# A change to a kernel

A Trainium2 kernel in raw Bass. Each change is traced through the code before it is run; then its result is given, and at the end why.

## The inputs

From the reference program:

~~~python
kernel_name = 'mk_adj_ffn_d4_adj_r2_c92a9f'
~~~

The reference program's inputs, by name, type and shape:

~~~text
x: float32 [2048, 128]
adj: int32 [2048, 2048]
L0_gnn_W: float32 [128, 128]
L0_gnn_b: float32 [128]
L0_ffn_W_in: float32 [128, 644]
L0_ffn_conv_w: float32 [384, 4]
L0_ffn_conv_b: float32 [384]
L0_ffn_dt_bias: float32 [4]
L0_ffn_A_log: float32 [4]
L0_ffn_D: float32 [4]
L0_ffn_norm_w: float32 [256]
L0_ffn_W_out: float32 [256, 128]
L0_ffn_W_lin: float32 [128, 128]
L0_ffn_b_lin: float32 [128]
L1_gnn_W1: float32 [128, 128]
L1_gnn_b1: float32 [128]
L1_gnn_W2: float32 [128, 128]
L1_gnn_b2: float32 [128]
L1_gnn_W3: float32 [128, 128]
L1_gnn_b3: float32 [128]
L1_gnn_a: float32 [2, 128]
L1_ffn_Wg: float32 [128, 8]
L1_ffn_bg: float32 [8]
L1_ffn_W1: float32 [8, 128, 256]
L1_ffn_b1: float32 [8, 256]
L1_ffn_W2: float32 [8, 256, 128]
L1_ffn_b2: float32 [8, 128]
L2_gnn_Wq: float32 [128, 128]
L2_gnn_Wk: float32 [128, 128]
L2_ffn_attention_mask: float32 [8, 1, 1, 2048]
L2_ffn_wr: float32 [128, 1]
L2_ffn_br: float32 [1]
L2_ffn_w1: float32 [128, 512]
L2_ffn_b1: float32 [512]
L2_ffn_w2: float32 [512, 128]
L2_ffn_b2: float32 [128]
L3_gnn_W: float32 [128, 128]
L3_gnn_a: float32 [256, 1]
L3_ffn_Wt: float32 [512, 128]
L3_ffn_bt: float32 [512]
L3_ffn_sl_cvx: float32 [512, 8]
L3_ffn_of_cvx: float32 [512, 8]
L3_ffn_sl_ccv: float32 [512, 8]
L3_ffn_of_ccv: float32 [512, 8]
L3_ffn_alpha: float32 [512]
L3_ffn_Wc: float32 [128, 512]
L3_ffn_bc: float32 [512]
L3_ffn_Wg: float32 [128, 512]
L3_ffn_bg: float32 [512]
L3_ffn_Wd: float32 [512, 128]
L3_ffn_bd: float32 [128]
~~~

## The kernel

This version passes the check below. Parts that the changes do not touch are left out, as marked.

~~~python
import numpy as np
import concourse.bass as bass
from concourse import mybir
from contextlib import ExitStack
F32 = mybir.dt.float32
BF16 = mybir.dt.bfloat16
I32 = mybir.dt.int32
ALU = mybir.AluOpType
ACT = mybir.ActivationFunctionType
AX = mybir.AxisListType.X
P = 128
N = 2048
D = 128
T = N // P
BLK = 512
NB = N // BLK
EPS = 1e-5
DEBUG = 0
LAYERS = 8
DIN, DST, KC, NH, HD = 256, 64, 4, 4, 64
XB = DIN + DST
E1, H1 = 8, 256
HT1 = E1 * H1 // P
H2 = 512
KSEL = N // 2 - 1
FF, PP = 512, 8
FT = FF // P
NEG = -1e30
FILL = -3.0e38
def build(nc, ins, out, dbg):
    with ExitStack() as ctx:
        def sb(name, shape, dt=F32):
            return ctx.enter_context(nc.sbuf_tensor(name, shape, dt))
        def sem(name):
            return ctx.enter_context(nc.semaphore(name))
        ps = ctx.enter_context(nc.psum_tensor("ps", [P, 8, BLK], F32))
        ps_wide = ps[:, :, :].rearrange("p (b k) n -> p b (k n)", b=2)
# ... lines 38 to 41 left out
        ident = sb("ident", [P, P])
        identb = sb("identb", [P, P], BF16)
        ones = sb("ones", [P, P])
        upper = sb("upper", [P, P])
        negtri = sb("negtri", [P, P])
        tri = sb("tri", [P, P])
        tric = sb("tric", [P, P])
        selx = sb("selx", [96, 32], BF16)
        seld = sb("seld", [96, 16], BF16)
        dW = sb("dW", [P, D // 2])
        stats = sb("stats", [P, T, 6])
        mv = sb("mv", [P, T, 2])
        lnv = sb("lnv", [P, 4, T])
        deg = sb("deg", [P, T])
        XT = xnT[:, 4:4 + N]
        W = {}
        def weight(name, shape):
            W[name] = sb("w_" + name, shape)
            return W[name]
# ... lines 61 to 77 left out
        AR = 19300
        W2E_AT = AR - HT1 * D
        arena = sb("arena", [P, AR])
        at = [0]
        def lay(*shape, dt=F32, parts=P, fresh=False, to=None):
            if fresh:
                at[0] = 0
            if to is not None:
                at[0] = to
            size = int(np.prod(shape))
            words = size if dt == F32 else (size + 1) // 2
            v = arena[0:parts, at[0]:at[0] + words]
            at[0] += words
            assert at[0] <= AR, at[0]
            if dt != F32:
                v = v.bitcast(dt)[:, 0:size]
            names = "abcd"[:len(shape)]
            if len(shape) > 1:
                v = v.rearrange(f"p ({' '.join(names)}) -> p {' '.join(names)}", **dict(zip(names, shape)))
            return v
# ... lines 98 to 106 left out
        def in_turn(eng, name, s, ins_):
            steps[name] += 1
            ins_.then_inc(s, 1)
            eng.wait_ge(s, steps[name])
        n_w = [0]
        block = ctx.enter_context(nc.Block())
        def bcast(v, n):
            return v.unsqueeze(len(v.shape)).broadcast_to(list(v.shape) + [n])
# ... lines 115 to 123 left out
        CT = lay(N, parts=DST)
        BT = xn[0:DST, :, :].rearrange("p t d -> p (t d)")
        xdt = lay(2, DIN); xdd = lay(2, DIN)
        rowin = lay(2, NH, P)
        EM = lay(2, NH, P)
# ... lines 129 to 136 left out
        DI = lay(NH, P)
# ... lines 138 to 192 left out
        RE = 6
# ... lines 194 to 212 left out
        h2_ps = sem("h2_ps"); h2_ready = sem("h2_ready"); o2_ps = sem("o2_ps"); o2_read = sem("o2_read")
        GF = 32
        NG = D // GF
        xg = lay(NG, N, dt=BF16, parts=3 * GF, fresh=True)
        xp3 = lay(3, N, dt=BF16)
        res = lay(N)
        Rp = lay(2, N, to=NG * N // 2)
        rowp = lay(2, N)
        sa = lay(2, FT)
        AF = [lay(N), lay(N), lay(N, to=0), lay(N)]
        big = mask[:, :, :].rearrange("p t n -> p (t n)").bitcast(F32)
        acc = big[:, 0:FT * N].rearrange("p (f n) -> p f n", f=FT)
        CL = big[:, FT * N:FT * N + N]; G = big[:, FT * N + N:FT * N + 2 * N]
        cvx = big[:, FT * N + 2 * N:FT * N + 3 * N]; ccv = big[:, FT * N + 3 * N:FT * N + 4 * N]
        xp3_ready = sem("xp3_ready"); xg_in = sem("xg_in"); sel_ready = sem("sel_ready")
        even_ps = sem("even_ps"); diff_ps = sem("diff_ps"); odd_ps = sem("odd_ps")
        diff_done = sem("diff_done"); row_done = sem("row_done"); gain_done = sem("gain_done")
        pair_sum = sem("pair_sum"); pair_rise = sem("pair_rise"); pair_acc = sem("pair_acc")
        acc_step = sem("acc_step")
        z_ready = sem("z_ready"); af_ready = sem("af_ready"); af_used = sem("af_used")
        cl_ps = sem("cl_ps"); cl_ready = sem("cl_ready"); gt_ready = sem("gt_ready")
        sa_ready = sem("sa_ready"); fused_ready = sem("fused_ready"); trop_mix = sem("trop_mix"); f_ps = sem("f_ps")
        ld = []
        def load(eng, dst, src):
            ld.append(1)
            eng.dma_start(dst, src).then_inc(w_loaded, 16)
        small_loads = [
            ("W0T", "W0T"), ("win", "win"), ("woutT", "woutT"), ("wlin", "wlin"), ("W1n", "W1n"), ("W2n", "W2n"),
# ... lines 241 to 246 left out
        N_W = len(small_loads) + len(row_loads) + 1 + 4 + 1 + 1
        def dump(sp, q):
            if DEBUG and q < LAYERS:
                sp.wait_ge(x_ready, q + 1)
                sp.dma_start(dbg[q].rearrange("(t p) d -> p t d", p=P), x[:, :, :]).then_inc(dbg_done, 16)
                sp.wait_ge(dbg_done, 16 * (q + 1))
        @block.sync
        def _(sp):
# ... lines 255 to 279 left out
            if LAYERS > 7:
                sp.wait_ge(xp3_ready, 1)
                for g in range(NG):
                    for k in range(3):
                        sp.dma_start(xg[k:3 * (GF - 1) + k + 1:3, g, :], xp3[g * GF:(g + 1) * GF, k, :]).then_inc(xg_in, 16)
            if LAYERS < 8:
                sp.wait_ge(x_ready, LAYERS)
# ... lines 287 to 294 left out
        def _(pool):
            def pin(i):
                in_turn(pool, "pool", pool_step, i)
# ... lines 298 to 316 left out
            pin(pool.affine_select(out=selx[:], in_=selx[:], compare_op=ALU.is_ge, fill=0.0, base=2,
                                   pattern=[[3, GF]], channel_multiplier=-1))
            pool.tensor_tensor(seld[:], selx[:, 0:GF:2], selx[:, 1:GF:2], ALU.subtract).then_inc(sel_ready, 1)
            pool.memset(xnT[:, 0:4], 0.0).then_inc(consts, 1)
            if LAYERS > 1:
# ... lines 322 to 334 left out
            def max_over_tokens(a):
                pool.wait_ge(a["smax_ready"], 1)
                pool.partition_all_reduce(a["S"], a["smax"], P, bass.bass_isa.ReduceOp.max).then_inc(a["S_ready"], 1)
            if LAYERS > 2:
                max_over_tokens(A1)
            if LAYERS > 6:
                max_over_tokens(A3)
            def tropical():
                A3t = acc[:, FT - 1, :]
                def pair(j, slot, first=False):
                    pool.wait_ge(row_done, j + 1)
                    if first:
                        pool.tensor_tensor(A3t, Rp[:, slot, :], rowp[:, slot, :], ALU.add).then_inc(pair_sum, 1)
                        return
                    pool.tensor_tensor(Rp[:, slot, :], Rp[:, slot, :], rowp[:, slot, :], ALU.add).then_inc(pair_sum, 1)
                    pool.wait_ge(gain_done, j)
                    pool.tensor_tensor(A3t, A3t, Rp[:, 1 - slot, :], ALU.add).then_inc(pair_acc, 1)
                    pool.wait_ge(pair_acc, j)
                    pool.wait_ge(pair_sum, j + 1)
                    pool.tensor_tensor(Rp[:, slot, :], Rp[:, slot, :], A3t, ALU.subtract).then_inc(pair_rise, 1)
                pool.wait_ge(acc_step, FT)
                pair(0, 0, first=True)
                pool.wait_ge(pair_sum, 1)
                pool.memset(Rp[:, 0, :], 0.0).then_inc(pair_rise, 1)
                pair(1, 1)
                with pool.Fori(1, D // 4) as i:
                    for s in range(2):
                        pair(i * 2 + s, s)
                pool.wait_ge(gain_done, D // 2)
                pool.tensor_tensor(A3t, A3t, Rp[:, 1, :], ALU.add).then_inc(pair_acc, 1)
                for f in range(FT):
                    pool.wait_ge(trop_mix, f + 1)
                    pool.wait_ge(gt_ready, NB * (f + 1))
                    pin(pool.tensor_tensor(cvx, cvx, CL, ALU.subtract))
                    pin(pool.tensor_tensor(cvx, cvx, G, ALU.mult))
                    pool.tensor_tensor(acc[:, f, :], cvx, CL, ALU.add).then_inc(fused_ready, 1)
            if LAYERS > 7:
                tropical()
        @block.tensor
        def _(pe):
            mm, tr = pe.matmul, pe.transpose
            def norm_transposes(q):
                for t in range(T):
                    pe.wait_ge(xn_ready, T * q + t + 1)
                    i = tr(ps[:, t // 4, (t % 4) * P:(t % 4 + 1) * P], xn[:, t, :], ident[:])
                    if t % 4 == 3:
                        i.then_inc(xnT_ps, 1)
            def tok(t):
                return XT[:, t * P:(t + 1) * P]
# ... lines 384 to 402 left out
            def mamba():
# ... lines 404 to 411 left out
                for c in range(T):
                    if c >= 2:
                        pe.wait_ge(xs_ready, c - 1)
                    for k in range(KC):
                        mm(ps[:, c % 2, 0:XB], xnT[:, 1 + c * P + k:1 + c * P + k + P], wk[:, k, 0:XB], start=(k == 0), stop=False)
                    mm(ps[:, c % 2, 0:XB], ones[0:1, :], W["convb_row"][:], start=False, stop=True).then_inc(xb_ps, 1)
                    if c >= 2:
                        pe.wait_ge(z_read, c - 1)
# ... lines 420 to 438 left out
                def rows(c):
                    pe.wait_ge(rowin_ready, c + 1)
                    if c >= 2:
                        pe.wait_ge(M_ready, c - 1)
                    for h in range(NH):
                        i = tr(ps[:, c % 2, h * P:(h + 1) * P], rowin[:, c % 2, h, :], ident[:])
                    i.then_inc(row_ps, 1)
                    mm(ps[:, 2 + c % 2, 0:P], BT[:, c * P:(c + 1) * P], CT[:, c * P:(c + 1) * P],
                       start=True, stop=True).then_inc(G_ps, 1)
# ... lines 448 to 544 left out
                def up(u):
                    b, e = units[u]
                    for k in range(2):
                        n = 2 * u + k
                        if n >= 4:
                            pe.wait_ge(h1_ready, n - 3)
                        mm(ps[:, n % 4, :], W["w1e"][:, (2 * e + k) * P:(2 * e + k + 1) * P],
                           XT[:, b * BLK:(b + 1) * BLK], start=True, stop=True).then_inc(h1_ps, 1)
# ... lines 553 to 578 left out
            def cosine():
# ... lines 580 to 587 left out
                for b in range(NB):
                    mm(ps[:, b, :], W["wqT"][:], XT[:, b * BLK:(b + 1) * BLK], start=True, stop=True).then_inc(QT_ps, 1)
                pe.wait_ge(QT_ready, NB)
                for t in range(T):
# ... lines 592 to 599 left out
                def score(n):
                    b, jt = items[n]
                    if n >= 2:
                        pe.wait_ge(sc_exp, n - 1)
                    mm(ps[:, n % 2, :], QT[:, jt * P:(jt + 1) * P], KnT[:, b * BLK:(b + 1) * BLK],
                       start=True, stop=True).then_inc(sc_ps, 1)
                def apply(n):
                    b, jt = items[n]
                    pe.wait_ge(p_ready, n + 1)
                    if jt == 0 and b:
                        pe.wait_ge(a2_read, b)
                    for i in range(4):
                        m = mm(ps[:, 2 + i, 0:D + 1], Er[:, n % RE, i * P:(i + 1) * P], xn1[:, jt, :],
                               start=(jt == 0), stop=(jt == T - 1))
                    m.then_inc(p_used, 1)
# ... lines 615 to 622 left out
            def depths():
# ... lines 624 to 634 left out
                HTILES = H2 // P
                def up(b):
                    for k in range(HTILES):
                        n = b * HTILES + k
                        if n >= 4:
                            pe.wait_ge(h2_ready, n - 3)
                        mm(ps[:, n % 4, :], W["w1m"][:, k * P:(k + 1) * P], XT[:, b * BLK:(b + 1) * BLK],
                           start=True, stop=True).then_inc(h2_ps, 1)
                def down(b):
                    pe.wait_ge(h2_ready, (b + 1) * HTILES)
                    for i in range(4):
                        t = 4 * b + i
                        if t >= 4:
                            pe.wait_ge(o2_read, t - 3)
                        for k in range(HTILES):
                            m = mm(ps[:, 4 + t % 4, 0:D], hT2[:, b % 2, k, i * P:(i + 1) * P], W["w2m"][:, k, :],
                                   start=(k == 0), stop=(k == HTILES - 1))
                        m.then_inc(o2_ps, 1)
# ... lines 653 to 659 left out
            if LAYERS > 6:
                attention(A3, 6, W["WVu3"], D + 2)
            def tropical():
                norm_transposes(7)
                pe.wait_ge(xg_in, 16 * 3 * NG)
                pe.wait_ge(sel_ready, 1)
                def spread(bank, sel, g):
                    for b in range(NB):
                        m = mm(ps[:, bank + b, :], sel.broadcast_to([3 * GF, P]), xg[:, g, b * BLK:(b + 1) * BLK],
                               start=True, stop=True)
                    return m
                for g in range(NG):
                    with pe.Fori(0, GF // 2) as i:
                        j = i + g * (GF // 2)
                        pe.wait_ge(acc_step, j * 6 + (FT + 1 - 3))
                        spread(0, selx[:, bass.ds(i * 2, 1)], g).then_inc(even_ps, 1)
                        pe.wait_ge(acc_step, j * 6 + (FT + 1))
                        spread(4, seld[:, bass.ds(i, 1)], g).then_inc(diff_ps, 1)
                        pe.wait_ge(diff_done, j + 1)
                        spread(4, selx[:, bass.ds(i * 2 + 1, 1)], g).then_inc(odd_ps, 1)
                for f in range(FT):
                    for g, w in enumerate(("Wc", "Wg")):
                        if f:
                            pe.wait_ge(cl_ready if g == 0 else gt_ready, NB * f)
                        elif g == 0:
                            pe.wait_ge(acc_step, 3 * D + FT + 1)
                        for b in range(NB):
                            mm(ps[:, 4 * g + b, :], W[w][:, f * P:(f + 1) * P], XT[:, b * BLK:(b + 1) * BLK],
                               start=True, stop=True).then_inc(cl_ps, 1)
                pe.wait_ge(fused_ready, FT)
                pe.wait_ge(cl_ready, NB * FT)
                pe.wait_ge(gt_ready, NB * FT)
                for t in range(T):
                    if t >= 8:
                        pe.wait_ge(x_ready, 7 + t - 7)
                    for f in range(FT):
                        m = mm(ps[:, t % 8, 0:D], acc[:, f, t * P:(t + 1) * P], W["Wd"][:, f, :], start=(f == 0), stop=(f == FT - 1))
                    m.then_inc(f_ps, 1)
# ... lines 698 to 700 left out
        def _(act):
            A = act.activation
            def ain(i):
                in_turn(act, "act", act_step, i)
            for jt in range(4):
                act.dma_start(stage_adj[:, jt, :], ins["adjT"][jt * P:(jt + 1) * P, :]).then_inc(adj_in[jt], 16)
            def norm(q):
                act.wait_ge(var_ready, q + 1)
                A(lnv[:, 1, :], lnv[:, 0, :], ACT.Sqrt).then_inc(sqrt_ready, 1)
                for b in range(NB):
                    act.wait_ge(xnT_ps, NB * q + b + 1)
                    A(XT[:, b * BLK:(b + 1) * BLK], ps[:, b, :], ACT.Copy).then_inc(xnT_ready, 1)
            norm(0)
            def mamba():
# ... lines 715 to 719 left out
                for c in range(T):
                    act.wait_ge(xb_ps, c + 1)
                    A(xs[:, c, :], ps[:, c % 2, 0:XB], ACT.Silu).then_inc(xs_ready, 1)
                    act.wait_ge(z_ps, c + 1)
                    A(small[:, 0, c * NH:(c + 1) * NH], ps[:, 2 + c % 2, DIN:DIN + NH], ACT.Copy).then_inc(dt_read, 1)
                    A(sz[:, c, :], ps[:, 2 + c % 2, 0:DIN], ACT.Silu).then_inc(z_read, 1)
                for g, dst in enumerate((BT, CT)):
                    for b in range(NB):
                        n = g * NB + b
                        act.wait_ge(bcT_ps, n + 1)
                        A(dst[:, b * BLK:(b + 1) * BLK], ps[0:DST, 4 + n % 4, :], ACT.Silu,
                          bias=W["convb_bc"][:, g:g + 1]).then_inc(bcT_ready, 1)
                A(Aneg, W["alog"][:], ACT.Exp).then_inc(alog_exp, 1)
                act.wait_ge(sp_e_ready, 1)
# ... lines 734 to 748 left out
                for c in range(T):
                    ain(A(yscr[:, 0, :], sz[:, c, :], ACT.Square, accum_out=small[:, 11, c:c + 1]))
                A(small[:, 11, T:2 * T], small[:, 11, 0:T], ACT.Copy).then_inc(sq_done, 1)
                act.wait_ge(yrms_var, 1)
                A(small[:, 11, 2 * T:3 * T], small[:, 11, T:2 * T], ACT.Sqrt).then_inc(yrms_sqrt, 1)
                for c in range(T):
                    act.wait_ge(yT_ps, c + 1)
                    if c >= 2:
                        act.wait_ge(mo_ps, c - 1)
                    A(yT[:, c % 2, :, :].rearrange("p k n -> p (k n)"), ps[:, c % 2, 0:2 * P], ACT.Copy).then_inc(yT_ready, 1)
            if LAYERS > 1:
                mamba()
            def attention(a, q):
                norm(q)
                act.wait_ge(a["arg_ready"], 1)
                A(a["ex"].rearrange("p k h t -> p (k h t)"), a["arg"].rearrange("p k h t -> p (k h t)"), ACT.Exp).then_inc(a["ex_ready"], 1)
                for h in range(a["heads"]):
                    for b in range(NB):
                        act.wait_ge(a["row_ps"], h * NB + b + 1)
                        A(a["row"][h][:, b * BLK:(b + 1) * BLK], ps[:, b, :], ACT.Copy).then_inc(a["row_ready"], 1)
            if LAYERS > 2:
                attention(A1, 2)
            def experts():
                norm(3)
                for b in range(NB):
                    act.wait_ge(emT_ps, b + 1)
                    A(emT[:, b * BLK:(b + 1) * BLK], ps[0:E1, b, :], ACT.Copy).then_inc(emT_ready, 1)
                for u in range(NB * E1):
                    e = u % E1
                    if u >= 4:
                        act.wait_ge(o1_ps, (u - 4) + (u - 4) // E1 + 2)
                    for k in range(2):
                        n = 2 * u + k
                        act.wait_ge(h1_ps, n + 1)
                        A(hT1[:, u % 4, k, :], ps[:, n % 4, :], ACT.Gelu, bias=W["b1c"][:, 2 * e + k:2 * e + k + 1]).then_inc(h1_ready, 1)
            if LAYERS > 3:
                experts()
            def cosine():
                norm(4)
                for b in range(NB):
                    act.wait_ge(QT_ps, b + 1)
                    A(QT[:, b * BLK:(b + 1) * BLK], ps[:, b, :], ACT.Copy).then_inc(QT_ready, 1)
                act.wait_ge(norm_sq, 1)
                A(qs[:, 2:4, :], qs[:, 0:2, :], ACT.Sqrt).then_inc(norm_sqrt, 1)
                for b in range(NB):
                    act.wait_ge(KnT_ps, b + 1)
                    A(KnT[:, b * BLK:(b + 1) * BLK], ps[:, b, :], ACT.Copy).then_inc(KnT_ready, 1)
                for n in range(NB * T):
                    jt = n % T
# ... lines 798 to 803 left out
            def depths():
                norm(5)
                for b in range(NB):
                    act.wait_ge(wrow_ps, b + 1)
                    A(wrow[:, b * BLK:(b + 1) * BLK], ps[:, b, :], ACT.Copy).then_inc(wrow_ready, 1)
                for n in range(NB * (H2 // P)):
                    b, k = divmod(n, H2 // P)
                    act.wait_ge(h2_ps, n + 1)
                    if b >= 2 and k == 0:
                        act.wait_ge(o2_ps, 4 * (b - 1))
                    A(hT2[:, b % 2, k, :], ps[:, n % 4, :], ACT.Gelu_apprx_tanh, bias=W["b1m"][:, k:k + 1]).then_inc(h2_ready, 1)
            if LAYERS > 5:
                depths()
            if LAYERS > 6:
                attention(A3, 6)
                act.wait_ge(elu_ready, 1)
                A(elu_m, elu_m, ACT.Exp).then_inc(elu_exp, 1)
            def tropical():
                norm(7)
                A(sa[:, 0, :], W["alpha"][:], ACT.Sigmoid).then_inc(sa_ready, 1)
                LT = FT - 1
                def pair(j, slot, first=False):
                    act.wait_ge(diff_ps, j + 1)
                    if not first:
                        act.wait_ge(pair_acc, j - 1)
                    A(Rp[:, slot, :], ps_wide[:, 1, :], ACT.Relu, bias=dW[:, bass.ds(j, 1)]).then_inc(diff_done, 1)
                    act.wait_ge(odd_ps, j + 1)
                    if not first:
                        act.wait_ge(pair_sum, j - 1)
                    A(rowp[:, slot, :], ps_wide[:, 1, :], ACT.Identity, bias=W["Wt"][:, LT, bass.ds(j * 2 + 1, 1)]).then_inc(row_done, 1)
                def gain(j, slot):
                    act.wait_ge(pair_rise, j + 1)
                    A(Rp[:, slot, :], Rp[:, slot, :], ACT.Relu).then_inc(gain_done, 1)
                pair(0, 0, first=True)
                pair(1, 1, first=True)
                gain(0, 0)
                with act.Fori(1, D // 4) as i:
                    for s in range(2):
                        pair(i * 2 + s, s)
                        gain(i * 2 + (s - 1), 1 - s)
                gain(D // 2 - 1, 1)
                n = 0
                for f in range(FT):
                    if f:
                        act.wait_ge(fused_ready, f)
                    for b in range(NB):
                        act.wait_ge(cl_ps, 8 * f + b + 1)
                        A(CL[:, b * BLK:(b + 1) * BLK], ps[:, b, :], ACT.Gelu, bias=W["bc"][:, f:f + 1]).then_inc(cl_ready, 1)
                    for b in range(NB):
                        act.wait_ge(cl_ps, 8 * f + NB + b + 1)
                        A(G[:, b * BLK:(b + 1) * BLK], ps[:, 4 + b, :], ACT.Sigmoid, bias=W["bgt"][:, f:f + 1]).then_inc(gt_ready, 1)
                    act.wait_ge(z_ready, f + 1)
                    for sl, of in (("slx", "ofx"), ("slc", "ofc")):
                        for p in range(PP):
                            if n >= 4:
                                act.wait_ge(af_used, n - 3)
                            A(AF[n % 4], acc[:, f, :], ACT.Identity, bias=W[of][:, f, p:p + 1],
                              scale=W[sl][:, f, p:p + 1]).then_inc(af_ready, 1)
                            n += 1
# ... lines 863 to 865 left out
        def _(dve):
            V = nc.vector
            def din(i):
                in_turn(dve, "dve", dve_step, i)
            def newton_rsqrt(v, s, r, tmp):
                din(V.reciprocal(r, s))
                din(V.tensor_tensor(tmp, v, r, ALU.mult))
                din(V.tensor_tensor(tmp, tmp, s, ALU.add))
                din(V.tensor_scalar(tmp, tmp, 0.5, None, ALU.mult))
                din(V.reciprocal(r, tmp))
            def norm(q):
                if DEBUG and q:
                    dve.wait_ge(dbg_done, 16 * q)
                for t in range(T):
                    i = V.bn_stats(stats[:, t, :], x[:, t, :])
                din(i)
                for t in range(T):
                    i = V.bn_aggr(mv[:, t, :], stats[:, t, :])
                din(i)
                V.tensor_scalar(lnv[:, 0, :], mv[:, :, 1], EPS, None, ALU.add).then_inc(var_ready, 1)
                dve.wait_ge(sqrt_ready, q + 1)
                newton_rsqrt(lnv[:, 0, :], lnv[:, 1, :], lnv[:, 2, :], lnv[:, 3, :])
                for t in range(T):
                    V.tensor_scalar(xn[:, t, :], x[:, t, :], mv[:, t, 0:1], lnv[:, 2, t:t + 1], ALU.subtract, ALU.mult).then_inc(xn_ready, 1)
            def split3(hi, mid, lo, src):
                din(V.tensor_copy(hi, src))
                din(V.tensor_tensor(src, src, hi, ALU.subtract))
                din(V.tensor_copy(mid, src))
                din(V.tensor_tensor(lo, src, mid, ALU.subtract))
# ... lines 895 to 907 left out
            for t in range(T):
# ... lines 909 to 913 left out
                i = V.scalar_tensor_tensor(x[:, t, :], R0[:, t % 8, :], rdeg[:, t:t + 1], x[:, t, :], ALU.mult, ALU.add)
                i.then_inc(agg_read if t < T - 1 else x_ready, 1)
            dve.wait_ge(x_ready, 1)
            def mamba():
                norm(1)
                dve.wait_ge(cw_loaded, 16)
                V.tensor_tensor(wk, cwb, W["win"][:, DIN + NH:].unsqueeze(1).broadcast_to([P, KC, DIN + 2 * DST]), ALU.mult).then_inc(wk_ready, 1)
                for h in range(NH):
                    i = V.tensor_scalar(DI[:, h, :], ident[:], W["Dh"][:, h:h + 1], None, ALU.mult)
# ... lines 923 to 925 left out
                def h4(u):
                    return u.rearrange("p (c h) -> p c h", h=NH)
# ... lines 928 to 950 left out
                def rowin_of(c):
                    if c >= 2:
                        dve.wait_ge(row_ps, c - 1)
                    for h in range(NH):
                        i = V.tensor_scalar(rowin[:, c % 2, h, :], negtri[:], small[:, 9, c * NH + h:c * NH + h + 1], None, ALU.add)
                    i.then_inc(rowin_ready, 1)
                rowin_of(0)
                def weigh(c):
                    dve.wait_ge(E_ready, c + 1)
                    dve.wait_ge(G_ps, c + 1)
                    V.tensor_tensor(EM[:, c % 2, :, :], EM[:, c % 2, :, :],
                                    ps[:, 2 + c % 2, 0:P].unsqueeze(1).broadcast_to([P, NH, P]), ALU.mult).then_inc(M_ready, 1)
# ... lines 963 to 1022 left out
                def values(h):
                    Fv, XP = a["Fv"], a["XP"][h]
                    for k in range(2):
                        V.tensor_tensor(Fv[:, :, k, 0:dh], VS[:, :, h * dh:(h + 1) * dh], bcast(ex[:, k, h, :], dh), ALU.mult)
                        i = V.tensor_copy(Fv[:, :, k, dh:w1], ex[:, k, h, :].unsqueeze(2))
                    din(i)
                    din(V.tensor_copy(XP[:, :, :, 0, :], Fv))
                    din(V.tensor_tensor(Fv, Fv, XP[:, :, :, 0, :], ALU.subtract))
                    din(V.tensor_copy(XP[:, :, :, 1, :], Fv))
                    V.tensor_tensor(XP[:, :, :, 2, :], Fv, XP[:, :, :, 1, :], ALU.subtract).then_inc(a["xp_ready"], 1)
                    dve.wait_ge(a["xp_ready"], h + 1)
                values(0)
                def masks(k, jt):
                    h, b = divmod(k, NB)
                    n = k * T + jt
                    if jt == 0:
                        dve.wait_ge(a["row_ready"], NB * h + b + 1)
                    if n >= ring:
                        dve.wait_ge(a["m_used"], n - ring + 1)
                    mk = mask[:, jt, b * BLK:(b + 1) * BLK]
                    din(V.scalar_tensor_tensor(a["M1"][:, n % ring, :], a["row"][h][:, b * BLK:(b + 1) * BLK],
                                               a["thr"][:, h, jt:jt + 1], mk, ALU.is_ge, ALU.mult))
                    V.tensor_tensor(a["M2"][:, n % ring, :], mk, a["M1"][:, n % ring, :], ALU.subtract).then_inc(a["m_ready"], 1)
# ... lines 1046 to 1082 left out
            def experts():
# ... lines 1084 to 1099 left out
                for u in range(NB * E1):
# ... lines 1101 to 1112 left out
                    m.then_inc(o1_read if u < NB * E1 - 1 else x_ready, 1)
                    dve.wait_ge(*((o1_read, n) if u < NB * E1 - 1 else (x_ready, 4)))
            if LAYERS > 3:
                experts()
            def cosine():
# ... lines 1118 to 1141 left out
                def evacuate(b):
                    dve.wait_ge(p_used, T * (b + 1))
                    for i in range(4):
                        m = V.reciprocal(ab[:, 2, 4 * b + i:4 * b + i + 1], ps[:, 2 + i, D:D + 1])
                    din(m)
                    din(V.tensor_tensor(ab[:, 2, 4 * b:4 * b + 4], ab[:, 2, 4 * b:4 * b + 4], ab[:, 0, 4 * b:4 * b + 4], ALU.mult))
                    for i in range(4):
                        t = 4 * b + i
                        m = V.scalar_tensor_tensor(x[:, t, :], ps[:, 2 + i, 0:D], ab[:, 2, t:t + 1], x[:, t, :], ALU.mult, ALU.add)
                    m.then_inc(a2_read if b < NB - 1 else x_ready, 1)
                for n in range(NB * T):
                    b, jt = divmod(n, T)
                    dve.wait_ge(sc_exp, n + 1)
                    V.tensor_tensor(Er[:, n % RE, :], Er[:, n % RE, :], mask[:, jt, b * BLK:(b + 1) * BLK], ALU.mult).then_inc(p_ready, 1)
                    if jt == 1 and b:
                        evacuate(b - 1)
# ... lines 1158 to 1161 left out
            def depths():
# ... lines 1163 to 1181 left out
                for t in range(T):
                    dve.wait_ge(o2_ps, t + 1)
                    din(V.tensor_tensor(junk[:, 0:D], ps[:, 4 + t % 4, 0:D], W["b2m"][:], ALU.add))
                    V.scalar_tensor_tensor(x[:, t, :], junk[:, 0:D], sw[:, t:t + 1], x[:, t, :], ALU.mult,
                                           ALU.add).then_inc(o2_read if t < T - 1 else x_ready, 1)
                    if t < T - 1:
                        dve.wait_ge(o2_read, t + 1)
# ... lines 1189 to 1191 left out
            def elu():
                V.tensor_scalar(elu_m, h3, 0.0, None, ALU.min).then_inc(elu_ready, 1)
                din(V.scalar_tensor_tensor(x[:, :, :], h3, 0.0, x[:, :, :], ALU.max, ALU.add))
                dve.wait_ge(elu_exp, 1)
                V.scalar_tensor_tensor(x[:, :, :], elu_m, -1.0, x[:, :, :], ALU.add, ALU.add).then_inc(x_ready, 1)
                dve.wait_ge(x_ready, 7)
            if LAYERS > 6:
                attention(A3, 6, D + 2)
                elu()
            def tropical():
                norm(7)
                for f in range(FT):
                    V.memset(acc[:, f, :], FILL).then_inc(acc_step, 1)
                dve.wait_ge(xn_ready, 8 * T)
                V.tensor_tensor(x[:, :, :], x[:, :, :], W["bd"][:].unsqueeze(1).broadcast_to([P, T, D]),
                                ALU.add).then_inc(acc_step, 1)
                dve.wait_ge(acc_step, FT + 1)
                dve.wait_ge(xnT_ready, 8 * NB)
                din(V.tensor_copy(xp3[:, 0, :], XT))
                din(V.tensor_tensor(res, XT, xp3[:, 0, :], ALU.subtract))
                din(V.tensor_copy(xp3[:, 1, :], res))
                V.tensor_tensor(dW[:], W["Wt"][:, FT - 1, 0:D:2], W["Wt"][:, FT - 1, 1:D:2], ALU.subtract)
                V.tensor_tensor(xp3[:, 2, :], res, xp3[:, 1, :], ALU.subtract).then_inc(xp3_ready, 1)
                with dve.Fori(0, D // 2) as i:
                    for s in range(2):
                        dve.wait_ge(row_done if s else even_ps, i + 1)
                        for f in range(FT - 1):
                            dve.wait_ge(acc_step, i * 6 + (3 * s + f + 1 + FT + 1 - 3))
                            V.scalar_tensor_tensor(acc[:, f, :], ps_wide[:, s, :], W["Wt"][:, f, bass.ds(i * 2 + s, 1)],
                                                   acc[:, f, :], ALU.add, ALU.max).then_inc(acc_step, 1)
                dve.wait_ge(acc_step, 3 * D + FT + 1)
                dve.wait_ge(sa_ready, 1)
                din(V.tensor_scalar(sa[:, 1, :], sa[:, 0, :], -1.0, 1.0, ALU.mult, ALU.add))
                n = 0
                for f in range(FT):
                    if f == FT - 1:
                        dve.wait_ge(pair_acc, D // 2)
                    V.tensor_scalar(acc[:, f, :], acc[:, f, :], W["bt"][:, f:f + 1], None, ALU.add).then_inc(z_ready, 1)
                for f in range(FT):
                    for dst, op in ((cvx, ALU.max), (ccv, ALU.min)):
                        if f and op == ALU.max:
                            dve.wait_ge(fused_ready, f)
                        for p in range(1, PP):
                            dve.wait_ge(af_ready, n + 2 if p == 1 else n + 1)
                            if p == 1:
                                V.tensor_tensor(dst, AF[n % 4], AF[(n + 1) % 4], op).then_inc(af_used, 2)
                                n += 2
                            else:
                                V.tensor_tensor(dst, dst, AF[n % 4], op).then_inc(af_used, 1)
                                n += 1
                            dve.wait_ge(af_used, n)
                    din(V.tensor_scalar(cvx, cvx, sa[:, 0, f:f + 1], None, ALU.mult))
                    V.scalar_tensor_tensor(cvx, ccv, sa[:, 1, f:f + 1], cvx, ALU.mult, ALU.add).then_inc(trop_mix, 1)
                for t in range(T):
                    dve.wait_ge(f_ps, t + 1)
                    V.tensor_tensor(x[:, t, :], x[:, t, :], ps[:, t % 8, 0:D], ALU.add).then_inc(x_ready, 1)
            if LAYERS > 7:
                tropical()
def layout(i):
    def tiles(w):
        return w.reshape(-1, P, w.shape[-1]).transpose(1, 0, 2)
    def cols(v):
        return v.reshape(-1, P).T
    win = i["L0_ffn_W_in"]
# ... lines 1256 to 1273 left out
        "Wt": tiles(i["L3_ffn_Wt"]), "bt": cols(i["L3_ffn_bt"]),
# ... lines 1275 to 1279 left out
def kernel(**inputs):
# ... lines 1281 to 1284 left out
    for name, a in layout({k: np.asarray(v) for k, v in inputs.items()}).items():
        a = np.ascontiguousarray(a)
        arrays[f"in_{name}"] = a
        aps[name] = nc.dram_tensor(f"in_{name}", a.shape, mybir.dt.from_np(a.dtype), kind="ExternalInput").ap()
    out = nc.dram_tensor("out_dram", (N, D), F32, kind="ExternalOutput").ap()
    dbg = nc.dram_tensor("dbg_dram", (8, N, D), F32, kind="ExternalOutput").ap() if DEBUG else None
# ... lines 1291 to 1294 left out
~~~

## The check

Each version is built for the chip and then run in the instruction-level simulator with its race detector on. The run must end, and the outputs must be finite and agree with the reference within bounds. A version can fail by a data race, a semaphore race, a deadlock, NaN or inf, wrong values, a read of memory that it has not written, or a refusal by the build. The simulator fills memory that was never written with NaN and refuses most reads of bytes that still belong to an earlier tile.

## Change 1, to the kernel above

~~~diff
--- before.py
+++ after.py
@@ -48,7 +48,7 @@
         tric = sb("tric", [P, P])
         selx = sb("selx", [96, 32], BF16)
         seld = sb("seld", [96, 16], BF16)
-        dW = sb("dW", [P, D // 2])
+        rise = sb("rise", [P, D // 2, FT]); bias = sb("bias", [P, 2, FT])
         stats = sb("stats", [P, T, 6])
         mv = sb("mv", [P, T, 2])
         lnv = sb("lnv", [P, 4, T])
@@ -216,19 +216,21 @@
         xg = lay(NG, N, dt=BF16, parts=3 * GF, fresh=True)
         xp3 = lay(3, N, dt=BF16)
         res = lay(N)
-        Rp = lay(2, N, to=NG * N // 2)
-        rowp = lay(2, N)
+        rise_m = lay(N + BLK * 2, to=NG * N // 2)
+        rise0 = lay(N)
+        rise1 = lay(2, N)
+        oddc = lay(2, N)
         sa = lay(2, FT)
-        AF = [lay(N), lay(N), lay(N, to=0), lay(N)]
+        AF = [lay(N, to=0), lay(N), lay(N), lay(N)]
         big = mask[:, :, :].rearrange("p t n -> p (t n)").bitcast(F32)
         acc = big[:, 0:FT * N].rearrange("p (f n) -> p f n", f=FT)
         CL = big[:, FT * N:FT * N + N]; G = big[:, FT * N + N:FT * N + 2 * N]
         cvx = big[:, FT * N + 2 * N:FT * N + 3 * N]; ccv = big[:, FT * N + 3 * N:FT * N + 4 * N]
-        xp3_ready = sem("xp3_ready"); xg_in = sem("xg_in"); sel_ready = sem("sel_ready")
-        even_ps = sem("even_ps"); diff_ps = sem("diff_ps"); odd_ps = sem("odd_ps")
-        diff_done = sem("diff_done"); row_done = sem("row_done"); gain_done = sem("gain_done")
-        pair_sum = sem("pair_sum"); pair_rise = sem("pair_rise"); pair_acc = sem("pair_acc")
-        acc_step = sem("acc_step")
+        xp3_ready = sem("xp3_ready"); xg_in = sem("xg_in"); sel_ready = sem("sel_ready"); rise_table = sem("rise_table")
+        bias_ready = sem("bias_ready"); fill_done = sem("fill_done"); bd_added = sem("bd_added")
+        diff_ps = sem("diff_ps"); odd_ps = sem("odd_ps"); even_ps = sem("even_ps"); pair_ps = sem("pair_ps")
+        odd_copied = sem("odd_copied"); rise_pe = sem("rise_pe"); rise_pool = sem("rise_pool"); sum_ready = sem("sum_ready")
+        single_step = sem("single_step"); pair_step = sem("pair_step"); sum_step = sem("sum_step")
         z_ready = sem("z_ready"); af_ready = sem("af_ready"); af_used = sem("af_used")
         cl_ps = sem("cl_ps"); cl_ready = sem("cl_ready"); gt_ready = sem("gt_ready")
         sa_ready = sem("sa_ready"); fused_ready = sem("fused_ready"); trop_mix = sem("trop_mix"); f_ps = sem("f_ps")
@@ -340,28 +342,14 @@
             if LAYERS > 6:
                 max_over_tokens(A3)
             def tropical():
-                A3t = acc[:, FT - 1, :]
-                def pair(j, slot, first=False):
-                    pool.wait_ge(row_done, j + 1)
-                    if first:
-                        pool.tensor_tensor(A3t, Rp[:, slot, :], rowp[:, slot, :], ALU.add).then_inc(pair_sum, 1)
-                        return
-                    pool.tensor_tensor(Rp[:, slot, :], Rp[:, slot, :], rowp[:, slot, :], ALU.add).then_inc(pair_sum, 1)
-                    pool.wait_ge(gain_done, j)
-                    pool.tensor_tensor(A3t, A3t, Rp[:, 1 - slot, :], ALU.add).then_inc(pair_acc, 1)
-                    pool.wait_ge(pair_acc, j)
-                    pool.wait_ge(pair_sum, j + 1)
-                    pool.tensor_tensor(Rp[:, slot, :], Rp[:, slot, :], A3t, ALU.subtract).then_inc(pair_rise, 1)
-                pool.wait_ge(acc_step, FT)
-                pair(0, 0, first=True)
-                pool.wait_ge(pair_sum, 1)
-                pool.memset(Rp[:, 0, :], 0.0).then_inc(pair_rise, 1)
-                pair(1, 1)
-                with pool.Fori(1, D // 4) as i:
+                def pair(j, slot):
+                    pool.wait_ge(rise_pool, j * 2 + 1)
+                    pool.tensor_tensor(rise0, rise0, oddc[:, slot, :], ALU.add).then_inc(sum_ready, 1)
+                    pool.wait_ge(rise_pool, j * 2 + 2)
+                    pool.tensor_tensor(rise1[:, slot, :], rise1[:, slot, :], oddc[:, slot, :], ALU.add).then_inc(sum_ready, 1)
+                with pool.Fori(0, D // 4) as i:
                     for s in range(2):
                         pair(i * 2 + s, s)
-                pool.wait_ge(gain_done, D // 2)
-                pool.tensor_tensor(A3t, A3t, Rp[:, 1, :], ALU.add).then_inc(pair_acc, 1)
                 for f in range(FT):
                     pool.wait_ge(trop_mix, f + 1)
                     pool.wait_ge(gt_ready, NB * (f + 1))
@@ -663,26 +651,54 @@
                 norm_transposes(7)
                 pe.wait_ge(xg_in, 16 * 3 * NG)
                 pe.wait_ge(sel_ready, 1)
-                def spread(bank, sel, g):
-                    for b in range(NB):
-                        m = mm(ps[:, bank + b, :], sel.broadcast_to([3 * GF, P]), xg[:, g, b * BLK:(b + 1) * BLK],
-                               start=True, stop=True)
+                def spread(bank, sel, g, half, stop=True):
+                    for b in range(2):
+                        c = half * 2 + b
+                        m = mm(ps[:, bank + b, :], sel.broadcast_to([3 * GF, P]), xg[:, g, c * BLK:(c + 1) * BLK],
+                               start=True, stop=stop)
                     return m
+                def add(bank, src):
+                    for b in range(2):
+                        m = mm(ps[:, bank + b, :], ident[:], src[:, b * BLK:(b + 1) * BLK], start=False, stop=True)
+                    return m
+                def pair(j, i, g, first=False):
+                    even, odd, diff = selx[:, bass.ds(i * 2, 1)], selx[:, bass.ds(i * 2 + 1, 1)], seld[:, bass.ds(i, 1)]
+                    if not first:
+                        pe.wait_ge(pair_step, j * 3 - 1)
+                    spread(4, odd, g, 0).then_inc(odd_ps, 1)
+                    if not first:
+                        pe.wait_ge(pair_step, j * 3)
+                    spread(6, odd, g, 1).then_inc(odd_ps, 1)
+                    if not first:
+                        pe.wait_ge(rise_pool, j * 2)
+                    spread(0, diff, g, 0).then_inc(diff_ps, 1)
+                    spread(2, diff, g, 1).then_inc(diff_ps, 1)
+                    pe.wait_ge(odd_copied, j * 2 + 1)
+                    spread(4, even, g, 0).then_inc(even_ps, 1)
+                    pe.wait_ge(odd_copied, j * 2 + 2)
+                    spread(6, odd, g, 0, stop=False)
+                    pe.wait_ge(rise_pe, j * 3 + 1)
+                    add(6, rise_m[:, 0:N // 2]).then_inc(pair_ps, 1)
+                    pe.wait_ge(single_step, j * 2 + 1)
+                    spread(4, odd, g, 1, stop=False)
+                    pe.wait_ge(rise_pe, j * 3 + 2)
+                    add(4, rise_m[:, N // 2:N]).then_inc(pair_ps, 1)
+                    pe.wait_ge(pair_step, j * 3 + 1)
+                    spread(6, odd, g, 1, stop=False)
+                    pe.wait_ge(rise_pe, j * 3 + 3)
+                    add(6, rise_m[:, N:]).then_inc(pair_ps, 1)
                 for g in range(NG):
-                    with pe.Fori(0, GF // 2) as i:
-                        j = i + g * (GF // 2)
-                        pe.wait_ge(acc_step, j * 6 + (FT + 1 - 3))
-                        spread(0, selx[:, bass.ds(i * 2, 1)], g).then_inc(even_ps, 1)
-                        pe.wait_ge(acc_step, j * 6 + (FT + 1))
-                        spread(4, seld[:, bass.ds(i, 1)], g).then_inc(diff_ps, 1)
-                        pe.wait_ge(diff_done, j + 1)
-                        spread(4, selx[:, bass.ds(i * 2 + 1, 1)], g).then_inc(odd_ps, 1)
+                    if g == 0:
+                        pair(0, 0, 0, first=True)
+                    with pe.Fori(int(g == 0), GF // 2) as i:
+                        pair(i + g * (GF // 2), i, g)
                 for f in range(FT):
                     for g, w in enumerate(("Wc", "Wg")):
                         if f:
                             pe.wait_ge(cl_ready if g == 0 else gt_ready, NB * f)
                         elif g == 0:
-                            pe.wait_ge(acc_step, 3 * D + FT + 1)
+                            pe.wait_ge(pair_step, 3 * D // 2)
+                            pe.wait_ge(rise_pool, D)
                         for b in range(NB):
                             mm(ps[:, 4 * g + b, :], W[w][:, f * P:(f + 1) * P], XT[:, b * BLK:(b + 1) * BLK],
                                start=True, stop=True).then_inc(cl_ps, 1)
@@ -821,27 +837,30 @@
             def tropical():
                 norm(7)
                 A(sa[:, 0, :], W["alpha"][:], ACT.Sigmoid).then_inc(sa_ready, 1)
-                LT = FT - 1
-                def pair(j, slot, first=False):
-                    act.wait_ge(diff_ps, j + 1)
-                    if not first:
-                        act.wait_ge(pair_acc, j - 1)
-                    A(Rp[:, slot, :], ps_wide[:, 1, :], ACT.Relu, bias=dW[:, bass.ds(j, 1)]).then_inc(diff_done, 1)
-                    act.wait_ge(odd_ps, j + 1)
-                    if not first:
-                        act.wait_ge(pair_sum, j - 1)
-                    A(rowp[:, slot, :], ps_wide[:, 1, :], ACT.Identity, bias=W["Wt"][:, LT, bass.ds(j * 2 + 1, 1)]).then_inc(row_done, 1)
-                def gain(j, slot):
-                    act.wait_ge(pair_rise, j + 1)
-                    A(Rp[:, slot, :], Rp[:, slot, :], ACT.Relu).then_inc(gain_done, 1)
-                pair(0, 0, first=True)
-                pair(1, 1, first=True)
-                gain(0, 0)
+                act.wait_ge(rise_table, 1)
+                def pair(j, slot, before=2):
+                    A(bias[:, slot, :], rise[:, bass.ds(j, 1), :].rearrange("p o k -> p (o k)"), ACT.Copy).then_inc(bias_ready, 1)
+                    if before > 1:
+                        act.wait_ge(sum_ready, j * 2 - 2)
+                    for n in range(2):
+                        h = slice(n * N // 2, (n + 1) * N // 2)
+                        act.wait_ge(odd_ps, j * 2 + (n + 1))
+                        A(oddc[:, slot, h], ps_wide[:, 1, h], ACT.Copy).then_inc(odd_copied, 1)
+                    act.wait_ge(bias_ready, j + 1)
+                    for n, (f, half) in enumerate(((2, 0), (2, 1), (3, 1))):
+                        if n < 2:
+                            act.wait_ge(diff_ps, j * 2 + (n + 1))
+                        A(rise_m[:, n * N // 2:(n + 1) * N // 2], ps_wide[:, 0, half * N // 2:(half + 1) * N // 2], ACT.Relu,
+                          bias=bias[:, slot, f:f + 1]).then_inc(rise_pe, 1)
+                    if before:
+                        act.wait_ge(sum_step, j * 2 - 1)
+                    A(rise0, ps_wide[:, 0, :], ACT.Relu, bias=bias[:, slot, 0:1]).then_inc(rise_pool, 1)
+                    A(rise1[:, slot, :], ps_wide[:, 0, :], ACT.Relu, bias=bias[:, slot, 1:2]).then_inc(rise_pool, 1)
+                pair(0, 0, before=0)
+                pair(1, 1, before=1)
                 with act.Fori(1, D // 4) as i:
                     for s in range(2):
                         pair(i * 2 + s, s)
-                        gain(i * 2 + (s - 1), 1 - s)
-                gain(D // 2 - 1, 1)
                 n = 0
                 for f in range(FT):
                     if f:
@@ -1201,31 +1220,64 @@
             def tropical():
                 norm(7)
                 for f in range(FT):
-                    V.memset(acc[:, f, :], FILL).then_inc(acc_step, 1)
+                    V.memset(acc[:, f, :], FILL).then_inc(fill_done, 1)
                 dve.wait_ge(xn_ready, 8 * T)
                 V.tensor_tensor(x[:, :, :], x[:, :, :], W["bd"][:].unsqueeze(1).broadcast_to([P, T, D]),
-                                ALU.add).then_inc(acc_step, 1)
-                dve.wait_ge(acc_step, FT + 1)
+                                ALU.add).then_inc(bd_added, 1)
+                dve.wait_ge(fill_done, FT)
                 dve.wait_ge(xnT_ready, 8 * NB)
                 din(V.tensor_copy(xp3[:, 0, :], XT))
                 din(V.tensor_tensor(res, XT, xp3[:, 0, :], ALU.subtract))
                 din(V.tensor_copy(xp3[:, 1, :], res))
-                V.tensor_tensor(dW[:], W["Wt"][:, FT - 1, 0:D:2], W["Wt"][:, FT - 1, 1:D:2], ALU.subtract)
+                V.tensor_tensor(rise[:].rearrange("p j f -> p f j"), W["Wt"][:, :, 0:D:2], W["Wt"][:, :, 1:D:2],
+                                ALU.subtract).then_inc(rise_table, 1)
                 V.tensor_tensor(xp3[:, 2, :], res, xp3[:, 1, :], ALU.subtract).then_inc(xp3_ready, 1)
-                with dve.Fori(0, D // 2) as i:
+                lo, hi = slice(0, N // 2), slice(N // 2, N)
+                def step(f, cols, src, feature):
+                    return V.scalar_tensor_tensor(acc[:, f, cols], src, W["Wt"][:, f, bass.ds(feature, 1)],
+                                                  acc[:, f, cols], ALU.add, ALU.max)
+                def last_sum(j, slot, f, second=False):
+                    dve.wait_ge(sum_ready, j * 2 + (f + 1))
+                    if second:
+                        dve.wait_ge(sum_step, j * 2 + (f - 1))
+                    step(f, slice(0, N), rise1[:, slot, :] if f else rise0, j * 2 + 1).then_inc(sum_step, 1)
+                def pair(j, slot, before=2):
+                    dve.wait_ge(even_ps, j + 1)
+                    if before:
+                        dve.wait_ge(single_step, j * 2)
+                    step(3, lo, ps_wide[:, 1, lo], j * 2).then_inc(single_step, 1)
+                    if before:
+                        last_sum(j - 1, 1 - slot, 0, second=before > 1)
+                    dve.wait_ge(pair_ps, j * 3 + 1)
+                    if before:
+                        dve.wait_ge(pair_step, j * 3 - 2)
+                    step(2, lo, ps_wide[:, 1, hi], j * 2 + 1).then_inc(pair_step, 1)
+                    dve.wait_ge(single_step, j * 2 + 1)
+                    step(3, lo, oddc[:, slot, lo], j * 2 + 1).then_inc(single_step, 1)
+                    dve.wait_ge(pair_ps, j * 3 + 2)
+                    if before:
+                        dve.wait_ge(pair_step, j * 3 - 1)
+                    step(2, hi, ps_wide[:, 1, lo], j * 2 + 1).then_inc(pair_step, 1)
+                    dve.wait_ge(pair_ps, j * 3 + 3)
+                    if before:
+                        dve.wait_ge(pair_step, j * 3)
+                    step(3, hi, ps_wide[:, 1, hi], j * 2 + 1).then_inc(pair_step, 1)
+                    if before:
+                        last_sum(j - 1, 1 - slot, 1, second=before > 1)
+                pair(0, 0, before=0)
+                pair(1, 1, before=1)
+                with dve.Fori(1, D // 4) as i:
                     for s in range(2):
-                        dve.wait_ge(row_done if s else even_ps, i + 1)
-                        for f in range(FT - 1):
-                            dve.wait_ge(acc_step, i * 6 + (3 * s + f + 1 + FT + 1 - 3))
-                            V.scalar_tensor_tensor(acc[:, f, :], ps_wide[:, s, :], W["Wt"][:, f, bass.ds(i * 2 + s, 1)],
-                                                   acc[:, f, :], ALU.add, ALU.max).then_inc(acc_step, 1)
-                dve.wait_ge(acc_step, 3 * D + FT + 1)
+                        pair(i * 2 + s, s)
+                for f in range(2):
+                    last_sum(D // 2 - 1, 1, f, second=True)
+                dve.wait_ge(sum_step, D)
+                dve.wait_ge(pair_step, 3 * D // 2)
+                dve.wait_ge(single_step, D)
                 dve.wait_ge(sa_ready, 1)
                 din(V.tensor_scalar(sa[:, 1, :], sa[:, 0, :], -1.0, 1.0, ALU.mult, ALU.add))
                 n = 0
                 for f in range(FT):
-                    if f == FT - 1:
-                        dve.wait_ge(pair_acc, D // 2)
                     V.tensor_scalar(acc[:, f, :], acc[:, f, :], W["bt"][:, f:f + 1], None, ALU.add).then_inc(z_ready, 1)
                 for f in range(FT):
                     for dst, op in ((cvx, ALU.max), (ccv, ALU.min)):
~~~

### Trace

1. The hunks, in order.
- Tensors: `dW` becomes `rise` [128,64,4] and `bias` [128,2,4], in SBUF.
- Arena: `Rp`, `rowp` go; `rise_m`, `rise0`, `rise1`, `oddc` come; `sa` and `AF` move.
- Semaphores: ten removed names, `acc_step` among them, are split into new ones (a few names kept).
- Pool: two in-place adds per pair, 64 pairs; no more access to `acc`.
- PE: per pair, odd into banks 4-7, diff into 0-3, even into 4-5, then three sums with `ident` accumulation. The final waits change.
- ACT: copies of `bias` and `oddc`, three `rise_m` chunks, `rise0`, `rise1`.
- DVE: `rise` table, new `step`, `last_sum`, `pair`, new end waits.

2. Arena addresses in words. `xg` is 0-4096, `xp3` 4096-7168, `res` 7168-9216. `rise_m` has 3072 words from 4096, ending at 7168; `rise0` ends at 9216, `rise1` at 13312, `oddc` at 17408, `sa` at 17416, under 19300. `AF` covers 0-8192. So `rise_m` lies on `xp3` and `rise0` on `res`. Is ACT's first write there early? It follows `odd_ps`, which PE raises after `pe.wait_ge(xg_in, 16 * 3 * NG)`; those DMAs read `xp3` after `xp3_ready`, after DVE's last read of `res`. Ordered.
   `sa` at 17408 is written after `norm(7)` on ACT, which follows xn of layer 7 and so `elu`; the earlier arena layers are over in the printed lines. Outside the arena, growth is about 800 bytes per partition; the whole total cannot be formed.

3. Arithmetic. max(even+We, odd+Wo) = odd + Wo + relu(even-odd + We-Wo). The `rise` table is We-Wo, stored [j][f]. Chunks `((2, 0), (2, 1), (3, 1))` go to words 0-1023, 1024-2047, 2048-3071.
   PE puts odd half 0 plus chunk 0 in banks 6-7, read by `step(2, lo, ps_wide[:, 1, hi]...)`; odd half 1 plus chunk 1 in banks 4-5, read by `step(2, hi, ...lo)`; odd half 1 plus chunk 2 in 6-7, read by `step(3, hi, ...)`. Feature tile 3 low takes even from 4-5 and odd from `oddc`. Tiles 0 and 1 take pool's sums. All four tiles and both halves are covered, each with the odd weight added in `step`.

4. Accumulation. `spread(..., stop=False)` starts each bank with `start=True`, and `add` follows with `start=False` on the same 512 columns and 128 partitions. By the Trainium skill's PSUM page a start clears the bank's written-bits and sets those of the columns written, so the add accumulates. No other matmul enters the bank between the two. `ident` and `rise_m` are fp32, 512 columns per matmul, which is legal.

5. Bank reuse for j=0, 1, 63. Pair 0 has no waits before banks 4-7 and 0-3. Is ACT still reading banks 0-3 for xnT? DVE waits `xnT_ready` at 8*NB before building `xp3`, and PE is behind `xg_in`. Closed.
   For j=1, bank 4-5 odd waits `pair_step` 2, pair 0's `step(2, hi)`; bank 6-7 waits 3, its `step(3, hi)`. Diff waits `rise_pool` 2, both last reads of banks 0-3. Even waits `odd_copied` 3; the odd in 6-7 waits 4; odd half 1 in 4-5 waits `single_step` 3, the even read; the last sum waits `pair_step` 4.
   For j=63 the values are 188, 189, 126, 127, 128, 127, 190, each reached by the matching increment. Can two engines meet in a bank? ACT copies 4-5 while DVE may still read 6-7 of the earlier pair, which are different banks; ACT copies 6-7 only after PE saw `pair_step` 3j.

6. ACT buffers. `bias[slot]` is overwritten at pair j while pair j-2 read it: in pair j-1 ACT waited `diff_ps`, and PE had waited `rise_pool` 2(j-1), so j-2's last read is done. The read after the write waits `bias_ready` j+1.
   `oddc[slot]`: pool's j-2 reads are closed by `sum_ready` 2j-2; DVE's j-2 read is `single_step` 2j-2, waited at the head of DVE pair j-1, before the `pair_step` 3j-1 that PE awaits for `odd_ps`.
   `rise_m`: pair j-1's third add has ended when DVE raises `pair_step` 3j, which precedes `odd_ps` 2j+2. `rise0`: ACT waits `sum_step` 2j-1, exactly `last_sum(j-1, 0)`. `rise1[slot]`: `last_sum(j-2, 1)` is count 2j-2, below it. With `before=1`, pair 1 waits `sum_step` 1, right.

7. Does pool read `oddc` high half safely? It waits only `rise_pool` 2j+1, not `odd_copied`. Both come from ACT, whose queue the Trainium skill calls strict FIFO, but issue order alone is not completion. The semaphore here sits on a later ACT instruction's completion, and the program's `norm` relies on the same thing (`din(i)` on the last `bn_stats` covers sixteen). PE's `odd_copied` wait covers the low half explicitly for DVE through `even_ps`. No separate evidence contradicts it.

8. DVE accumulators. `acc[3]` low: enters at `single_step` 2j, then 2j+1. `acc[2]` low waits `pair_step` 3j-2, `acc[2]` high 3j-1, `acc[3]` high 3j: each names the previous write of the same half. `last_sum(j)` waits `sum_step` 2j-1 for f=0 and 2j for f=1, the previous writes of acc[0] and acc[1]. `fill_done` FT covers the fills.
   `bd_added` has no waiter. Is x read stale later? Later DVE instructions with `din` waits complete after it on the same engine, long before x is read at `f_ps`. The removed `acc_step` wait also held `xp3`; nothing there needs x.

9. Deadlock. DVE pair j needs `even_ps`, which needs ACT's copies of pair j, which precede ACT's `sum_step` 2j-1 wait. DVE then does `last_sum(j-1, 0)`, needing pool on pair j-1 only, which ACT finished earlier. ACT resumes, and raises `rise_pool` for PE's next pair. `rise_pe` comes before that wait, so PE's sums do not wait on it. The ACT wait on `rise_table` comes after `norm(7)` has raised `xnT_ready`, so DVE reaches the table. No cycle.

10. The end. DVE does `last_sum(63, 1, 0)` and f=1 with `sum_ready` 127 and 128, then waits 128, 192, 128. PE waits `pair_step` 192 = 3*128//2 and `rise_pool` 128 before banks 0-7 are rewritten. `AF` is written after `z_ready`, so after every read of `xg`, `rise_m` and `rise0`. The removed `pair_acc` wait guarded pool's writes to acc[3], which no longer exist.

11. Legality and semaphores. Pool touches only SBUF; DVE takes one PSUM input per `step`; each semaphore in the loops is raised by a single engine. Five more semaphores and more register expressions are used; their totals cannot be formed.

12. No fault was reached. The riskiest access is ACT's rewrite of `rise_m` and `rise0` under PE and DVE, closed by the `odd_ps` chain and `act.wait_ge(sum_step, j * 2 - 1)`. The residual risk is same-engine completion order in step 7 and unseen resource limits. The forecast is a pass.

Verdict before the run: it passes the check (chance of passing: 86 in 100).

### Result

The version passed the check.

## Why change 1 passed

A near version deadlocked:

~~~text
DeadlockException: Deadlock detected!
simulate(): machine quiescent with 9 timeline(s) still parked — deadlock:
  Core 0: PE waits for ACT, ACT waits for DVE, DVE waits for PE.
  The program has branches, so an instruction said to be still to come may never run.
  Core 0: PE is stuck at I-9496 (FusedRegOps, just before kernel.py:657): odd_copied (Sem238) is 2 and must be >= 3. ACT I-5833 (Activation, kernel.py:848) would add 1, but comes 1 instruction after I-5831, where ACT is stuck; 5 more instructions would add to it.
[cut]
~~~

From that version to this one (the hunks that bear on the fault; 3 others are left out):

~~~diff
--- before.py
+++ after.py
@@ -853,11 +853,10 @@
                         A(rise_m[:, n * N // 2:(n + 1) * N // 2], ps_wide[:, 0, half * N // 2:(half + 1) * N // 2], ACT.Relu,
                           bias=bias[:, slot, f:f + 1]).then_inc(rise_pe, 1)
-                    if not first:
+                    if before:
                         act.wait_ge(sum_step, j * 2 - 1)
                     A(rise0, ps_wide[:, 0, :], ACT.Relu, bias=bias[:, slot, 0:1]).then_inc(rise_pool, 1)
                     A(rise1[:, slot, :], ps_wide[:, 0, :], ACT.Relu, bias=bias[:, slot, 1:2]).then_inc(rise_pool, 1)
-                pair(0, 0, first=True)
-                act.wait_ge(sum_step, 1)
-                pair(1, 1, first=True)
+                pair(0, 0, before=0)
+                pair(1, 1, before=1)
                 with act.Fori(1, D // 4) as i:
                     for s in range(2):
~~~

The tightest point is pair 1 on ACT. `rise0` is one buffer, so ACT must not rewrite it before DVE's `last_sum(0, ...)` has read it, yet that read lies inside DVE's pair 1, behind `dve.wait_ge(even_ps, j + 1)`. PE raises `even_ps` 2 only after `odd_copied` reaches 3, which takes ACT's first `oddc` copy of pair 1.

The near version put `act.wait_ge(sum_step, 1)` in front of the whole of `pair(1, 1, first=True)`, so before that copy. Its message shows PE stuck at `odd_copied` 2 needing 3, with ACT I-5833 unreached behind I-5831, and the cycle PE, ACT, DVE. The message is cut before it names the ACT and DVE waits; `sum_step` 1 and `even_ps` 2 are likely, from the code.

This version keeps the wait inside `pair`: `if before:` then `act.wait_ge(sum_step, j * 2 - 1)`, directly ahead of the write of `rise0`. For j = 1 that is still `sum_step` 1, but both `oddc` copies and the three `rise_m` chunks have already been issued.

The deciding rule comes from the code: a wait on a queue holds everything behind it, so it must stand after every instruction that its own increment depends on.

The pass shows nothing about the chip.

The trace in hindsight. The forecast was right. Step 9 decided it: "ACT's copies of pair j, which precede ACT's `sum_step` 2j-1 wait" is the order that the near version broke at j = 1.

Step 1 is false twice. "ten removed names": seven go (`diff_done`, `row_done`, `gain_done`, `pair_sum`, `pair_rise`, `pair_acc`, `acc_step`). Pool's "no more access to `acc`": the later `pool.tensor_tensor(acc[:, f, :], cvx, CL, ALU.add)` remains.

Step 7's high half of `oddc` rested on ACT completing in order; the run shows only that the detector accepts it. Step 2's claim that earlier arena layers are over rested partly on left-out attention lines. Step 11's doubt about unseen totals is settled: the build accepted them.

To carry over. When a loop over several engines is peeled and a first-trip wait is placed by hand, check that nothing behind that wait on its queue is needed to produce the increment it awaits; here it belongs just before the write it guards.
